# A change to a kernel

A Trainium2 kernel in raw Bass. Each change is traced through the code before it is run; then its result is given, and at the end why.

## The inputs

From the reference program:

~~~python
kernel_name = 'mk_seq_preln_d1_jaxref_r4_29c9e0'
_drawn_inputs = setup_inputs
def setup_inputs(seed: int=0):
    np.random.seed(seed)
    _w = jnp.asarray
    def _L0_attn_setup():
        import jax, jax.numpy as jnp
        import numpy as np
        NUM_HEADS = 16
        def _l2_normalize_complex(z):
            n = jnp.sqrt(jnp.sum(jnp.abs(z) ** 2, axis=-1, keepdims=True))
            return z / n
        key = jax.random.key(seed)
        k1, k2, k3, k4 = jax.random.split(key, 4)
        B, S, D = (4, 1024, 512)
        scale = 1.0 / np.sqrt(D)
        return {'x': jax.random.normal(k1, (B, S, D), dtype=jnp.float32), 'W_q': jax.random.normal(k2, (D, D), dtype=jnp.float32) * scale, 'W_kv': jax.random.normal(k3, (D, D), dtype=jnp.float32) * scale, 'W_o': jax.random.normal(k4, (D, D), dtype=jnp.float32) * scale}
    _L0_attn_in = _L0_attn_setup()
    def _L0_ffn_setup():
        import jax, jax.numpy as jnp
        import numpy as np
        B, S, H, I = (1, 64, 512, 1536)
        def _quantized_matmul(x, w, scale):
            wq = w.astype(jnp.float8_e4m3fn).astype(x.dtype)
            y = jnp.einsum('bsi,io->bso', x, wq)
            return y * scale
        key = jax.random.key(seed)
        ks = jax.random.split(key, 7)
        return {'x': jax.random.normal(ks[0], (B, S, H), dtype=jnp.float32), 'gate_w': jax.random.normal(ks[1], (H, I), dtype=jnp.float32) * 0.02, 'up_w': jax.random.normal(ks[2], (H, I), dtype=jnp.float32) * 0.02, 'down_w': jax.random.normal(ks[3], (I, H), dtype=jnp.float32) * 0.02, 'gate_scale': jax.random.uniform(ks[4], (I,), dtype=jnp.float32, minval=0.5, maxval=1.5), 'up_scale': jax.random.uniform(ks[5], (I,), dtype=jnp.float32, minval=0.5, maxval=1.5), 'down_scale': jax.random.uniform(ks[6], (H,), dtype=jnp.float32, minval=0.5, maxval=1.5)}
    _L0_ffn_in = _L0_ffn_setup()
    _d = {'L0_attn_x': _L0_attn_in['x'], 'L0_attn_W_q': _L0_attn_in['W_q'], 'L0_attn_W_kv': _L0_attn_in['W_kv'], 'L0_attn_W_o': _L0_attn_in['W_o'], 'L0_ffn_gate_w': _L0_ffn_in['gate_w'], 'L0_ffn_up_w': _L0_ffn_in['up_w'], 'L0_ffn_down_w': _L0_ffn_in['down_w'], 'L0_ffn_gate_scale': _L0_ffn_in['gate_scale'], 'L0_ffn_up_scale': _L0_ffn_in['up_scale'], 'L0_ffn_down_scale': _L0_ffn_in['down_scale']}
    _x0 = _d['L0_attn_x']
    _d['L0_attn_x'] = jax.random.normal(jax.random.fold_in(jax.random.key(seed), 1), (4, 512, 512), dtype=_x0.dtype)
    del _x0
    return _d
def setup_inputs(seed=0):
    import zlib
    import numpy as np
    out = dict(_drawn_inputs(seed))
    spreads = {}
    factors = {}
    for name, (base, spread) in spreads.items():
        noise = np.random.default_rng([zlib.crc32(name.encode()), seed]).standard_normal(out[name].shape)
        drawn = base * np.exp(spread * noise) if base else spread * noise
        out[name] = jnp.asarray(drawn.astype(out[name].dtype))
    for name, factor in factors.items():
        out[name] = (out[name] * factor).astype(out[name].dtype)
    return out
~~~

## The kernel

This version passes the check below.

~~~python
import numpy as np
import concourse.bass as bass
from concourse import mybir
from contextlib import ExitStack
F32 = mybir.dt.float32
F32R = mybir.dt.float32r
F16 = mybir.dt.float16
BF16 = mybir.dt.bfloat16
U16 = mybir.dt.uint16
ALU = mybir.AluOpType
ACT = mybir.ActivationFunctionType
AX = mybir.AxisListType
P = 128
NB = 4
NT = 4
KT = 4
D = 512
NI = 12
NH = 16
HD = 32
EPS = 1e-5
def constants():
    n = np.arange(HD)[:, None]
    j = np.arange(16)[None, :]
    ang = 2.0 * np.pi * n * j / HD
    alt = np.where(n[:, 0] % 2 == 0, 1.0, -1.0)
    fre, fim = np.sqrt(2.0) * np.cos(ang), -np.sqrt(2.0) * np.sin(ang)
    fre[:, 0], fim[:, 0] = 1.0, alt
    ire, iim = np.cos(ang) / HD, -np.sin(ang) / HD
    ire[:, 0], iim[:, 0] = 1.0 / HD, alt / HD
    fwd = np.zeros((P, 2, 64))
    inv = np.zeros((P, 2, 2, P))
    for h in range(4):
        r = slice(HD * h, HD * h + HD)
        fwd[r, 0, 16 * h:16 * h + 16] = fre
        fwd[r, 1, 16 * h:16 * h + 16] = fim
        for par in range(2):
            c = 16 * (4 * par + h)
            inv[r, par, 0, c:c + 16] = ire
            inv[r, par, 1, c:c + 16] = iim
    ident = np.eye(P)
    tri = np.triu(np.ones((P, P)))
    ones = np.ones((P, P))
    return (np.concatenate([fwd.reshape(P, -1), ident], 1).astype(np.float32),
            np.concatenate([inv.reshape(P, -1), tri, ones], 1).astype(np.float32))
class Line:
    def __init__(self, sem):
        self.sem, self.n, self.q = sem, 0, []
    def do(self, fn, *after, mark=True):
        self.q.append((fn, after, mark))
        if mark:
            self.n += 1
        return (self.sem, self.n)
    def run(self, eng):
        for fn, after, mark in self.q:
            for sem, value in after:
                eng.wait_ge(sem, value)
            ins = fn(eng)
            if mark:
                ins.then_inc(self.sem, 1)
def build(nc, x, xT, w_q, w_kv, woT, gate_w, up_w, down_w, gs_d, us_d, ds_d, cst_d, cst2_d, out):
    ctx = ExitStack()
    with ctx:
        def sb(name, shape, dt):
            return ctx.enter_context(nc.sbuf_tensor(name, shape, dt))
        def sem(name):
            return ctx.enter_context(nc.semaphore(name))
        cst = sb("cst", [P, 256], F32)
        gu = sb("gu", [P, 3, 8, 512], F16)
        dw = sb("dw", [P, NI, 512], F32R)
        wf = sb("wf", [P, 2, 2, KT, 512], F32R)
        wo = sb("wo", [P, 2, KT, 512], F32R)
        xTr = sb("xTr", [P, 2, 512], F32)
        xTs = sb("xTs", [P, 2, KT, 512], F32R)
        qk = sb("qk", [P, NT, 2, 512], F32)
        ks = sb("ks", [P, 2, NT, 512], F16)
        tu = sb("tu", [P, 2, 512], F32)
        pT = sb("pT", [P, 2, 512], F32R)
        h = sb("h", [P, 2, NT, 512], F32)
        hT = sb("hT", [P, 2, 2, KT, 512], F16)
        fu = sb("fu", [P, 2, 2, 512], F32R)
        sl = sb("sl", [P, 2, 512], F32)
        ff = sb("ff", [P, 2, 512], F32)
        ds = sb("ds", [P, 512], F32)
        gs = sb("gs", [P, NI], F32)
        us = sb("us", [P, NI], F32)
        tr16 = sb("tr16", [P, 2, P], F16)
        mq = sb("mq", [P, 3, 512], BF16)
        bst = sb("bst", [P, 8, 6], F32)
        mv1 = sb("mv1", [P, NT, 2], F32)
        mv2 = sb("mv2", [P, NT, 2], F32)
        S = sb("S", [P, NT, 32], F32)
        E, Q, y0, ya, yy = (sb(n, [P, NT, 33], F32) for n in ("E", "Q", "y0", "ya", "yy"))
        rv = sb("rv", [P, NT], F32)
        sc = sb("sc", [P, NT, 32], F32)
        E2 = sb("E2", [P, 5, NT], F32)
        wst = sb("wst", [P, 8, 6], F32)
        wmv = sb("wmv", [P, 8, 2], F32)
        fwd = cst[:, 0:128].rearrange("p (a c) -> p a c", a=2)
        ident = cst[:, 128:256]
        cst2 = sl[:, :, :].rearrange("p a n -> p (a n)")[:, 0:768]
        inv = cst2[:, 0:512].rearrange("p (a c) -> p a c", a=4)
        stage = hT[:, 1, :, :, :].rearrange("p a k n -> p (a k n)").bitcast(F32).rearrange("p (s n) -> p s n", s=4)
        raw = [hT[:, 0, :, :, :].rearrange("p a k n -> p (a k n)").bitcast(F32).rearrange("p (s n) -> p s n", s=4),
               gu[:, 1, :, :].rearrange("p k n -> p (k n)").bitcast(F32).rearrange("p (s n) -> p s n", s=4)]
        woR = gu[:, 2, :, :].rearrange("p k n -> p (k n)").bitcast(F32).rearrange("p (s n) -> p s n", s=4)
        def bank(name):
            return ctx.enter_context(nc.psum_tensor(name, [P, 512], F32))
        bd = [bank(f"bd{i}") for i in range(NT)]
        bg, bu = bank("bg"), bank("bu")
        ba = [bank("ba0"), bank("ba1")] + [bg, bu] + bd
        pe, act, dve, pool = (Line(sem(n)) for n in ("s_pe", "s_act", "s_dve", "s_pool"))
        sp = Line(sem("s_sp"))
        sent = {}
        def dma(dst, src, name, *after):
            if name not in sent:
                sent[name] = [sem("d_" + name), 0]
            s = sent[name]
            s[1] += 16
            sp.do(lambda e: e.dma_start(dst, src).then_inc(s[0], 16), *after, mark=False)
            return (s[0], s[1])
        a_free = [[] for _ in ba]
        a_next, a_banks = [0], [8]
        def a_bank():
            i = a_next[0] % a_banks[0]
            a_next[0] += 1
            return i
        xtr_free = [[], []]
        xts_read = []
        t_xts = {}
        t_xtr = {}
        def load_xT(b, k):
            slot = k % 2
            src = xT[P * k:P * k + P, D * b:D * b + D]
            if b == 0:
                t_xtr[b, k] = dma(h[:, 1, k, :], src, f"x1{k}")
            else:
                t_xtr[b, k] = dma(xTr[:, slot, :], src, f"xtr{slot}", *xtr_free[slot])
        def split_xT(b, k, on=pool):
            src = h[:, 1, k, :] if b == 0 else xTr[:, k % 2, :]
            hi = act.do(lambda e: e.activation(xTs[:, 0, k, :], src, ACT.Copy), t_xtr[b, k], *xts_read)
            lo = on.do(lambda e: e.tensor_tensor(xTs[:, 1, k, :], src, xTs[:, 0, k, :].bitcast(F32), ALU.subtract), hi)
            if b == 0:
                h_free[1].append([hi, lo])
            else:
                xtr_free[k % 2] = [hi, lo]
            t_xts[b, k] = lo
        t_x = {}
        h_free = [[], []]
        t_mv1 = {}
        mv1_read = []
        def load_x(b):
            for t in range(NT):
                after = h_free[b % 2][t] if h_free[b % 2] else ()
                t_x[b, t] = dma(h[:, b % 2, t, :], x[D * b + P * t:D * b + P * t + P, :], f"x{b % 2}{t}", *after)
        def stats1(b, t):
            st = dve.do(lambda e: e.bn_stats(bst[:, t, :], h[:, b % 2, t, :]), t_x[b, t])
            t_mv1[b, t] = dve.do(lambda e: e.bn_aggr(mv1[:, t, :], bst[:, t, :]), st)
        qk_free = {}
        t_S = {}
        t_qk = {}
        sq_free = [[], []]
        t_sq = {}
        def round_one(b):
            if b == 0:
                rnd(pool)
                expo()
        def qk_piece(b, t):
            for w in range(2):
                qk_mm(b, t, w)
                qk_sum(b, t, w)
                round_one(b - 1)
        def qk_mm(b, t, w):
            i = a_bank()
            first = True
            for k in range(KT):
                for part_x, part_w in ((0, 0), (0, 1), (1, 0)):
                    after = a_free[i] if first else []
                    if part_x == part_w:
                        after = after + [t_xts[b, k], t_wf[w, k]]
                    last = k == KT - 1 and part_x == 1
                    pe_t = pe.do(lambda e, w=w, k=k, part_x=part_x, part_w=part_w, first=first, last=last, i=i: e.matmul(
                        ba[i][:, :], xTs[:, part_x, k, P * t:P * t + P], wf[:, w, part_w, k, :],
                        start=first, stop=last), *after, mark=last)
                    first = False
            t_sq[b, t, w] = act.do(lambda e, i=i, w=w: e.activation(tu[:, w, :], ba[i][:, :], ACT.Square), pe_t, *sq_free[w])
            cp = act.do(lambda e, i=i, w=w: e.activation(qk[:, t, w, :], ba[i][:, :], ACT.Copy),
                        *qk_free.get((t, w), []))
            a_free[i] = [cp]
            t_qk[b, t, w] = cp
            if t == NT - 1:
                xts_read[:] = [pe_t]
        def qk_sum(b, t, w):
            v = tu[:, w, :].rearrange("p (a c j) -> p c a j", a=2, c=NH)
            red = dve.do(lambda e: e.tensor_reduce(S[:, t, NH * w:NH * w + NH], v, AX.XY, ALU.add), t_sq[b, t, w])
            sq_free[w] = [red]
            t_S[b, t] = red
        def refined_rsqrt(e_ap, q_ap, y_ap, a_ap, out_ap, ready, meanwhile=lambda: None):
            sq = act.do(lambda e: e.activation(q_ap, e_ap, ACT.Sqrt), ready)
            meanwhile()
            r = dve.do(lambda e: e.reciprocal(y_ap, q_ap), sq)
            a = dve.do(lambda e: e.scalar_tensor_tensor(out=a_ap, in0=y_ap, scalar=-0.5, in1=y_ap,
                                                        op0=ALU.mult, op1=ALU.mult), r)
            b = dve.do(lambda e: e.tensor_tensor(a_ap, a_ap, e_ap, ALU.mult), a)
            return dve.do(lambda e: e.scalar_tensor_tensor(out=out_ap, in0=a_ap, scalar=1.5, in1=y_ap,
                                                           op0=ALU.add, op1=ALU.mult), b)
        t_sc = {}
        def norm_piece(b, ts, meanwhile=lambda: None):
            g = slice(ts[0], ts[-1] + 1)
            n = len(ts)
            ve = dve.do(lambda e: e.tensor_scalar(E[:, g, 0], mv1[:, g, 1], EPS, None, ALU.add), t_mv1[b, ts[-1]])
            r = dve.do(lambda e: e.reciprocal(rv[:, g], E[:, g, 0]), ve)
            ss = dve.do(lambda e: e.tensor_tensor(E[:, g, 1:33], S[:, g, :], rv[:, g].unsqueeze(2).broadcast_to([P, n, 32]),
                                                  ALU.mult), r, t_S[b, ts[-1]])
            y = refined_rsqrt(E[:, g, :], Q[:, g, :], y0[:, g, :], ya[:, g, :], yy[:, g, :], ss, meanwhile)
            m = dve.do(lambda e: e.tensor_tensor(sc[:, g, :], yy[:, g, 1:33], yy[:, g, 0:1].broadcast_to([P, n, 32]),
                                                 ALU.mult), y)
            for t in ts:
                t_sc[b, t] = m
        t_qn = {}
        t_ks = {}
        ks_free = {}
        def head_scale(t, w):
            return sc[:, t, NH * w:NH * w + NH].unsqueeze(1).unsqueeze(3).broadcast_to([P, 2, NH, 16])
        def split_heads(ap):
            return ap.rearrange("p (a c j) -> p a c j", a=2, c=NH)
        def scale_kv(b, t):
            kn = dve.do(lambda e: e.tensor_tensor(split_heads(qk[:, t, 1, :]), split_heads(qk[:, t, 1, :]),
                                                  head_scale(t, 1), ALU.mult), t_sc[b, t], t_qk[b, t, 1])
            hi = act.do(lambda e: e.activation(ks[:, 0, t, :], qk[:, t, 1, :], ACT.Copy), kn, *ks_free.get(t, []))
            t_ks[b, t] = pool.do(lambda e: e.tensor_tensor(ks[:, 1, t, :], qk[:, t, 1, :], ks[:, 0, t, :], ALU.subtract), hi)
        def scale_q(b, t, on=dve):
            t_qn[b, t] = on.do(lambda e: e.tensor_tensor(split_heads(qk[:, t, 0, :]), split_heads(qk[:, t, 0, :]),
                                                         head_scale(t, 0), ALU.mult), t_sc[b, t], t_qk[b, t, 0])
        t_p = {}
        tu_free = [[], []]
        t_c = {}
        def tri_piece(b, t):
            tri_mm(b, t)
            product(b, t)
        def tri_mm(b, t):
            i = a_bank()
            for s in range(t + 1):
                for part in range(2):
                    first, last = s == 0 and part == 0, s == t and part == 1
                    c = pe.do(lambda e, s=s, part=part, first=first, last=last: e.matmul(
                        ba[i][:, :], tr16[:, 0 if s == t else 1, :], ks[:, part, s, :], start=first, stop=last),
                        *(([*a_free[i]] + [t_ks[b, t], t_tr16]) if first else []), mark=last)
            if t == NT - 1:
                for s in range(NT):
                    ks_free[s] = [c]
            t_c[b, t] = (i, c)
        def product(b, t):
            i, c = t_c[b, t]
            qn = qk[:, t, 0, :]
            own = b > 0 or t == 2
            buf = tu if own else ff
            T, U = buf[:, 0, :], buf[:, 1, :]
            tt = dve.do(lambda e: e.tensor_tensor(T, qn, ba[i][:, :], ALU.mult), c, t_qn[b, t],
                        *tu_free[own], *(sq_free[0] + sq_free[1] if own else []))
            dve.do(lambda e: e.tensor_tensor(U[:, 0:256], qn[:, 0:256], ba[i][:, 256:512], ALU.mult))
            u = dve.do(lambda e: e.tensor_tensor(U[:, 256:512], qn[:, 256:512], ba[i][:, 0:256], ALU.mult))
            a_free[i] = [u]
            r = pool.do(lambda e: e.tensor_tensor(qn[:, 0:256], T[:, 0:256], T[:, 256:512], ALU.subtract), u)
            m = pool.do(lambda e: e.tensor_tensor(qn[:, 256:512], U[:, 0:256], U[:, 256:512], ALU.add))
            z = pool.do(lambda e: e.tensor_copy(split_heads(qn)[:, :, :, 0], split_heads(T)[:, :, :, 0]), r, m)
            tu_free[own] = [z]
            if own:
                sq_free[:] = [[z], [z]]
            t_p[b, t] = z
        pTs = [pT[:, :, :], fu[:, 0, :, :], fu[:, 1, :, :]]
        pT_free = [[], [], []]
        pT_next, pT_bufs = [0], [3]
        pT_at = {}
        t_pT = {}
        def pt_piece(b, t):
            i = a_bank()
            for j in range(KT):
                tp = pe.do(lambda e, j=j: e.transpose(ba[i][:, P * j:P * j + P], qk[:, t, 0, P * j:P * j + P], ident),
                           *([*a_free[i], t_p[b, t]] if j == 0 else []), mark=j == KT - 1)
            qk_free[t, 0] = [tp]
            n = pT_next[0] % pT_bufs[0]
            pT_next[0] += 1
            pT_at[b, t] = n
            dst = pTs[n]
            hi = act.do(lambda e: e.activation(dst[:, 0, :], ba[i][:, :], ACT.Copy), tp, *pT_free[n])
            lo = dve.do(lambda e: e.tensor_tensor(dst[:, 1, :], ba[i][:, :], dst[:, 0, :].bitcast(F32), ALU.subtract), hi)
            a_free[i] = [lo]
            t_pT[b, t] = lo
        t_h = {}
        t_mv2 = {}
        def o_piece(b, t):
            i = a_bank()
            first = True
            src = pTs[pT_at[b, t]]
            for j in range(KT):
                for part_p, part_w in ((0, 0), (0, 1), (1, 0)):
                    last = j == KT - 1 and part_p == 1
                    o = pe.do(lambda e, j=j, part_p=part_p, part_w=part_w, first=first, last=last: e.matmul(
                        ba[i][:, :], src[:, part_p, P * j:P * j + P], wo[:, part_w, j, :], start=first, stop=last),
                        *(([*a_free[i], t_pT[b, t]] + t_wo) if first else []), mark=last)
                    first = False
            pT_free[pT_at[b, t]] = [o]
            hh = h[:, b % 2, t, :]
            t_h[b, t] = dve.do(lambda e: e.tensor_tensor(hh, ba[i][:, :], hh, ALU.add), o, t_x[b, t])
            a_free[i] = [t_h[b, t]]
            st = dve.do(lambda e: e.bn_stats(bst[:, 4 + t, :], hh), t_h[b, t])
            t_mv2[b, t] = dve.do(lambda e: e.bn_aggr(mv2[:, t, :], bst[:, 4 + t, :]), st)
        t_r2 = {}
        def ln2_piece(b, ts, meanwhile=lambda: None):
            g = slice(ts[0], ts[-1] + 1)
            ve = dve.do(lambda e: e.tensor_scalar(E2[:, 0, g], mv2[:, g, 1], EPS, None, ALU.add), t_mv2[b, ts[-1]])
            r = refined_rsqrt(E2[:, 0, g], E2[:, 1, g], E2[:, 2, g], E2[:, 3, g], E2[:, 4, g], ve, meanwhile)
            for t in ts:
                t_r2[b, t] = r
        t_hT = {}
        hT_free = [[], []]
        t_hn = {}
        def hn_piece(b, t):
            hn = qk[:, t, 1, :]
            t_hn[b, t] = dve.do(lambda e: e.tensor_scalar(hn, h[:, b % 2, t, :], mv2[:, t, 0:1], E2[:, 4, t:t + 1],
                                                          ALU.subtract, ALU.mult), t_r2[b, t], t_ks[b, t])
        def ht_piece(b, t):
            i = a_bank()
            for k in range(KT):
                tp = pe.do(lambda e, k=k: e.transpose(ba[i][:, P * k:P * k + P], qk[:, t, 1, P * k:P * k + P], ident),
                           *([*a_free[i], t_hn[b, t]] if k == 0 else []), mark=k == KT - 1)
            qk_free[t, 1] = [tp]
            src = ba[i][:, :].rearrange("p (k n) -> p k n", k=KT)
            hi_ap = hT[:, b % 2, 0, :, P * t:P * t + P]
            lo_ap = hT[:, b % 2, 1, :, P * t:P * t + P]
            hi = act.do(lambda e: e.activation(hi_ap, src, ACT.Copy), tp, *hT_free[b % 2])
            lo = dve.do(lambda e: e.tensor_tensor(lo_ap, src, hi_ap, ALU.subtract), hi)
            a_free[i] = [lo]
            t_hT[b, t] = lo
        t_silu = {}
        t_f = {}
        ff_free = [[], []]
        ff_next = [0]
        pending = []
        g_free, u_free = [], []
        fu_free = [[], []]
        t_fu = {}
        def gu_piece(b, i):
            nonlocal g_free, u_free
            c, col = i // 4, P * (i % 4)
            n = b * NI + i
            for w, bk, free in ((0, bg, g_free), (1, bu, u_free)):
                for k in range(KT):
                    for part in range(2):
                        first, last = k == 0 and part == 0, k == KT - 1 and part == 1
                        m = pe.do(lambda e, w=w, bk=bk, k=k, part=part, first=first, last=last: e.matmul(
                            bk[:, :], gu[:, c, 4 * w + k, col:col + P], hT[:, b % 2, part, k, :], start=first, stop=last),
                            *((free + [t_hT[b, t] for t in range(NT)] + t_gu[c]) if first else []), mark=last)
                if w == 0:
                    tg = m
                else:
                    tu_ = m
            if i == NI - 1:
                hT_free[b % 2] = [tu_]
            s = sl[:, n % 2, :]
            r = ff_next[0] % 2
            ff_next[0] += 1
            f = ff[:, r, :]
            si = act.do(lambda e: e.activation(s, bg[:, :], ACT.Silu, scale=gs[:, i:i + 1]), tg, t_sc_load,
                        *([t_f[n - 2]] if n >= 2 else wo_raw_read))
            g_free = [si]
            t_f[n] = dve.do(lambda e: e.scalar_tensor_tensor(out=f, in0=bu[:, :], scalar=us[:, i:i + 1], in1=s,
                                                             op0=ALU.mult, op1=ALU.mult), tu_, si, *ff_free[r])
            u_free = [t_f[n]]
            pending.append((n, r, f))
        def split_f():
            n, r, f = pending.pop()
            hi = act.do(lambda e: e.activation(fu[:, n % 2, 0, :], f, ACT.Copy), t_f[n], *fu_free[n % 2])
            lo = dve.do(lambda e: e.tensor_tensor(fu[:, n % 2, 1, :], f, fu[:, n % 2, 0, :].bitcast(F32), ALU.subtract), hi)
            ff_free[r] = [hi, lo]
            t_fu[n] = lo
        d_free = [[] for _ in range(NT)]
        t_d = {}
        def d_piece(b, i):
            n = b * NI + i
            for t in range(NT):
                for part in range(2):
                    t_d[t] = pe.do(lambda e, t=t, part=part: e.matmul(
                        bd[t][:, :], fu[:, n % 2, part, P * t:P * t + P], dw[:, i, :],
                        start=i == 0 and part == 0, stop=i == NI - 1 and part == 1),
                        *((([t_fu[n]] + t_dw[i]) if t == 0 else []) + (d_free[t] if i == 0 else []) if part == 0 else []),
                        mark=part == 1)
            fu_free[n % 2] = [t_d[NT - 1]]
        def fin_piece(b):
            freed = []
            for t in range(NT):
                r = ff_next[0] % 2
                ff_next[0] += 1
                y = ff[:, r, :]
                hh = h[:, b % 2, t, :]
                m = dve.do(lambda e, t=t, y=y: e.tensor_tensor(y, bd[t][:, :], ds[:, :], ALU.mult), t_d[t], t_sc_load, *ff_free[r])
                d_free[t] = [m]
                on = dve if b == NB - 1 else pool
                a = on.do(lambda e, y=y, hh=hh: e.tensor_tensor(hh, y, hh, ALU.add), m)
                ff_free[r] = [a]
                freed.append([dma(out[D * b + P * t:D * b + P * t + P, :], hh, f"o{b % 2}{t}", a)])
            h_free[b % 2] = freed
        chunks = []
        for c in range(3):
            for w, src in ((0, gate_w), (1, up_w)):
                for k in range(KT):
                    chunks.append((src[P * k:P * k + P, 512 * c:512 * c + 512], gu[:, c, 4 * w + k, :], c, None))
            for i in range(4 * c, 4 * c + 4):
                chunks.append((down_w[P * i:P * i + P, :], dw[:, i, :], c, i))
        t_gu = {c: [] for c in range(3)}
        t_dw = {}
        st_free = [[] for _ in range(4)]
        t_st = {}
        mq_free = [[], [], []]
        def load_chunk(n):
            t_st[n] = dma(stage[:, n % 4, :], chunks[n][0], f"st{n % 4}", *st_free[n % 4])
        MQ = 3
        e_next, r_next = [0], [0]
        t_e = {}
        def expo(count=1):
            for _ in range(count):
                n = e_next[0]
                if n == len(chunks):
                    return
                assert n < r_next[0] + MQ
                e_next[0] += 1
                m = mq[:, n % MQ, :]
                top = stage[:, n % 4, :].bitcast(U16).rearrange("p (n t) -> p n t", t=2)[:, :, 1]
                x = dve.do(lambda e, m=m, top=top: e.tensor_scalar(m.bitcast(U16), top, 0x7F80, 0x0040,
                                                                   ALU.bitwise_and, ALU.bitwise_or),
                           t_st[n], *mq_free[n % MQ])
                t_e[n] = dve.do(lambda e, m=m: e.tensor_scalar(m, m, 1.5 * 2.0 ** -6, 2.0 ** 20, ALU.max, ALU.mult), x)
        def rnd(*on):
            for eng in on:
                n = r_next[0]
                if n == len(chunks):
                    return
                r_next[0] += 1
                _, dst, c, i = chunks[n]
                w, m = stage[:, n % 4, :], mq[:, n % MQ, :]
                after = wo_raw_read if (i is None and c == 2) else raw_read[1] if (i is None and c == 1) else []
                a = eng.do(lambda e, w=w, m=m: e.tensor_tensor(w, w, m, ALU.add), t_e[n])
                b = eng.do(lambda e, w=w, m=m, dst=dst: e.tensor_tensor(dst, w, m, ALU.subtract), a, *after)
                mq_free[n % MQ] = [b]
                st_free[n % 4] = [b]
                if i is None:
                    t_gu[c].append(b)
                else:
                    t_dw[i] = [b]
                if n + 4 < len(chunks):
                    load_chunk(n + 4)
                else:
                    hT_free[1].append(b)
        t_raw = {}
        for w, src in ((0, w_q), (1, w_kv)):
            for f in range(KT):
                t_raw[w, f] = dma(raw[w][:, f, :], src[P * f:P * f + P, :], f"raw{w}{f}")
            if w == 0:
                t_cst = dma(cst[:, :], cst_d, "cst")
        for k in range(KT):
            load_xT(0, k)
        load_chunk(0)
        load_chunk(1)
        t_cst2 = dma(cst2, cst2_d, "cst2")
        load_x(0)
        load_chunk(2)
        load_chunk(3)
        t_woR = dma(woR, woT.rearrange("(f p) n -> p f n", p=P), "woR")
        load_xT(1, 0)
        load_xT(1, 1)
        dma(gs[:, :], gs_d, "sc")
        dma(us[:, :], us_d, "sc")
        t_sc_load = dma(ds[:, :], ds_d.rearrange("(a n) -> a n", a=1).broadcast_to([P, D]), "sc")
        t_wf = {}
        raw_read = [[], []]
        wo_raw_read = []
        def center():
            js = [(w, f, KT * w + f) for w in range(2) for f in range(KT)]
            st, ag, out = {}, {}, ([], [])
            for step in range(len(js) + 2):
                if step < len(js):
                    w, f, j = js[step]
                    st[j] = dve.do(lambda e, w=w, f=f, j=j: e.bn_stats(wst[:, j, :], raw[w][:, f, :]), t_raw[w, f])
                if 1 <= step <= len(js):
                    j = step - 1
                    ag[j] = dve.do(lambda e, j=j: e.bn_aggr(wmv[:, j, :], wst[:, j, :]), st[j])
                if 2 <= step:
                    w, f, j = js[step - 2]
                    if w == 0:
                        ng = dve.do(lambda e, j=j: e.tensor_scalar(wmv[:, j, 1:2], wmv[:, j, 0:1], -1.0, None, ALU.mult), ag[j])
                        out[w].append(act.do(lambda e, f=f, j=j: e.activation(raw[0][:, f, :], raw[0][:, f, :], ACT.Identity,
                                                                              bias=wmv[:, j, 1:2]), ng))
                    else:
                        out[w].append(dve.do(lambda e, f=f, j=j: e.tensor_scalar(raw[1][:, f, :], raw[1][:, f, :], wmv[:, j, 0:1],
                                                                                 None, ALU.subtract), ag[j]))
            return out
        def transform(w, t_c):
            at = [a_bank() for _ in range(KT)]
            done = {}
            for f in range(KT):
                for k, i in enumerate(at):
                    view = ba[i][:, :].rearrange("p (a n) -> p a n", a=2)
                    done[k] = pe.do(lambda e, f=f, view=view, k=k: e.matmul(
                        view[:, :, 64 * f:64 * f + 64], raw[w][:, f, P * k:P * k + P], fwd, start=True, stop=True),
                        *(a_free[i] + [t_cst] if f == 0 else []), *([t_c[f]] if k == 0 else []), mark=f == KT - 1)
            raw_read[w] = [done[KT - 1]]
            return at, done
        def split_wf(w, at, done):
            for k, i in enumerate(at):
                hi = act.do(lambda e, i=i, k=k: e.activation(wf[:, w, 0, k, :], ba[i][:, :], ACT.Copy), done[k])
                lo = dve.do(lambda e, i=i, k=k: e.tensor_tensor(wf[:, w, 1, k, :], ba[i][:, :],
                                                                wf[:, w, 0, k, :].bitcast(F32), ALU.subtract), hi)
                a_free[i] = [lo]
                t_wf[w, k] = lo
        t_wo = []
        def transform_o():
            for j in range(KT):
                part, half = j // 2, j % 2
                i = a_bank()
                for par in range(2):
                    m = pe.do(lambda e, i=i, par=par, part=part, half=half: e.matmul(
                        ba[i][:, :], inv[:, 2 * par + part, :], woR[:, 2 * half + par, :], start=par == 0, stop=par == 1),
                        *(a_free[i] + [t_woR, t_cst2] if par == 0 else []), mark=par == 1)
                hi = act.do(lambda e, i=i, j=j: e.activation(wo[:, 0, j, :], ba[i][:, :], ACT.Copy), m)
                lo = dve.do(lambda e, i=i, j=j: e.tensor_tensor(wo[:, 1, j, :], ba[i][:, :],
                                                                wo[:, 0, j, :].bitcast(F32), ALU.subtract), hi)
                a_free[i] = [lo]
                t_wo[:] = [lo]
                wo_raw_read[:] = [m]
        one = dve.do(lambda e: e.memset(Q[:, 0, 0:1], 1.0))
        act.do(lambda e: e.activation(Q[:, 0, 1:2], Q[:, 0, 0:1], ACT.Sqrt), one)
        t_c0, t_c1 = center()
        wf0 = transform(0, t_c0)
        split_xT(0, 0)
        split_xT(0, 1)
        split_xT(0, 2, dve)
        split_xT(0, 3, dve)
        split_wf(0, *wf0)
        wf1 = transform(1, t_c1)
        expo(2)
        split_wf(1, *wf1)
        hT_free[0] = raw_read[0]
        rnd(pool)
        expo()
        rnd(pool)
        qk_mm(0, 0, 0)
        qk_mm(0, 0, 1)
        qk_sum(0, 0, 0)
        qk_sum(0, 0, 1)
        t_tr16 = act.do(lambda e: e.activation(tr16[:, :, :], cst2[:, 512:768].rearrange("p (a n) -> p a n", a=2), ACT.Copy),
                        t_cst2)
        qk_mm(0, 1, 0)
        qk_mm(0, 1, 1)
        for t in range(NT):
            stats1(0, t)
        expo(2)
        rnd(pool, pool)
        qk_sum(0, 1, 0)
        qk_sum(0, 1, 1)
        norm_piece(0, [0, 1], lambda: expo(2))
        rnd(pool, pool)
        qk_mm(0, 2, 0)
        qk_mm(0, 2, 1)
        scale_kv(0, 0)
        scale_kv(0, 1)
        qk_sum(0, 2, 0)
        qk_sum(0, 2, 1)
        qk_mm(0, 3, 0)
        qk_mm(0, 3, 1)
        scale_q(0, 0)
        scale_q(0, 1)
        expo(1)
        qk_sum(0, 3, 0)
        qk_sum(0, 3, 1)
        split_xT(1, 0)
        split_xT(1, 1)
        load_xT(1, 2)
        load_xT(1, 3)
        tri_mm(0, 0)
        tri_mm(0, 1)
        norm_piece(0, [2, 3], lambda: product(0, 0))
        scale_kv(0, 2)
        scale_kv(0, 3)
        product(0, 1)
        scale_q(0, 2)
        scale_q(0, 3)
        load_x(1)
        transform_o()
        pt_piece(0, 0)
        tri_mm(0, 2)
        product(0, 2)
        pt_piece(0, 1)
        tri_mm(0, 3)
        product(0, 3)
        o_piece(0, 0)
        pt_piece(0, 2)
        o_piece(0, 1)
        pt_piece(0, 3)
        ln2_piece(0, [0, 1], lambda: expo(1))
        split_xT(1, 2)
        split_xT(1, 3)
        hn_piece(0, 0)
        hn_piece(0, 1)
        rnd(pool, pool)
        o_piece(0, 2)
        o_piece(0, 3)
        ln2_piece(0, [2, 3], lambda: expo(1))
        hn_piece(0, 2)
        hn_piece(0, 3)
        ht_piece(0, 0)
        ht_piece(0, 1)
        rnd(pool)
        qk_mm(1, 0, 0)
        ht_piece(0, 2)
        ht_piece(0, 3)
        qk_mm(1, 0, 1)
        expo()
        rnd(pool)
        qk_sum(1, 0, 0)
        expo()
        rnd(pool)
        qk_sum(1, 0, 1)
        expo()
        rnd(pool)
        expo()
        a_banks[0] = 2
        pT_bufs[0] = 1
        fu_free[:] = pT_free[1:]
        g_free, u_free = a_free[2], a_free[3]
        for t in range(NT):
            d_free[t] = a_free[4 + t]
            ff_free[t % 2] = tu_free[0]
        def before_d(b, slot):
            if slot in (0, 1) and (b, slot) != (1, 0):
                qk_piece(b, slot)
            if slot == 2:
                qk_piece(b, 3)
            if 6 <= slot <= 9:
                o_piece(b, slot - 6)
            if 5 <= slot <= 8:
                pt_piece(b, slot - 5)
            if slot == 3:
                scale_kv(b, 0)
            if 4 <= slot <= 7:
                tri_piece(b, slot - 4)
            if slot == 10:
                ht_piece(b, 0)
                ht_piece(b, 1)
            if slot == 11:
                ht_piece(b, 3)
        def behind_d(b, slot):
            if slot == 1:
                qk_piece(b, 2)
                for t in range(NT):
                    stats1(b, t)
                    if t == 1:
                        round_one(b - 1)
            if slot == 2:
                norm_piece(b, range(NT))
            if slot == 3:
                scale_kv(b, 1)
                scale_q(b, 0)
                scale_kv(b, 2)
                scale_kv(b, 3)
            if slot == 4:
                for t in range(1, NT):
                    scale_q(b, t)
            if slot == 9:
                ln2_piece(b, range(NT))
                for t in range(NT):
                    hn_piece(b, t)
            if slot == 10:
                ht_piece(b, 2)
        for b in range(NB):
            for i in range(NI):
                gu_piece(b, i)
                if i < 4:
                    round_one(b)
                if b + 1 < NB:
                    before_d(b + 1, i)
                if (b, i) != (0, 0):
                    d_piece(*divmod(b * NI + i - 1, NI))
                split_f()
                if i not in (2, 3):
                    round_one(b)
                if b + 1 < NB:
                    behind_d(b + 1, i)
                if i == 0 and b > 0:
                    fin_piece(b - 1)
                    if b + 1 < NB:
                        load_x(b + 1)
                if b + 2 < NB:
                    if i == 4:
                        load_xT(b + 2, 0)
                        load_xT(b + 2, 1)
                    if 6 <= i < 10:
                        split_xT(b + 2, i - 6)
                        if i < 8:
                            load_xT(b + 2, i - 4)
                if i > 2:
                    round_one(b)
        d_piece(NB - 1, NI - 1)
        fin_piece(NB - 1)
        for name, s in sent.items():
            if name[0] == "o":
                sp.do(lambda e: e.nop(), (s[0], s[1]), mark=False)
        with nc.Block() as block:
            @block.sync
            def _(e):
                sp.run(e)
            @block.tensor
            def _(e):
                pe.run(e)
            @block.scalar
            def _(e):
                act.run(e)
            @block.vector
            def _(e):
                dve.run(e)
            @block.gpsimd
            def _(e):
                pool.run(e)
def kernel(L0_attn_x, L0_attn_W_q, L0_attn_W_kv, L0_attn_W_o, L0_ffn_gate_w, L0_ffn_up_w, L0_ffn_down_w,
           L0_ffn_gate_scale, L0_ffn_up_scale, L0_ffn_down_scale):
    import concourse.bacc as bacc
    from concourse.bass_utils import run_bass_kernel_spmd
    x = np.ascontiguousarray(np.asarray(L0_attn_x).reshape(NB * D, D))
    cst, cst2 = constants()
    arrays = {
        "x": x,
        "xT": np.ascontiguousarray(x.T),
        "w_q": np.ascontiguousarray(L0_attn_W_q),
        "w_kv": np.ascontiguousarray(L0_attn_W_kv),
        "woT": np.ascontiguousarray(np.asarray(L0_attn_W_o).T),
        "gate_w": np.ascontiguousarray(L0_ffn_gate_w),
        "up_w": np.ascontiguousarray(L0_ffn_up_w),
        "down_w": np.ascontiguousarray(L0_ffn_down_w),
        "gs": np.ascontiguousarray(np.asarray(L0_ffn_gate_scale).reshape(NI, P).T),
        "us": np.ascontiguousarray(np.asarray(L0_ffn_up_scale).reshape(NI, P).T),
        "ds": np.ascontiguousarray(L0_ffn_down_scale),
        "cst": cst,
        "cst2": cst2,
    }
    nc = bacc.Bacc("TRN2", target_bir_lowering=False, num_devices=1)
    args = [nc.dram_tensor(n + "_dram", a.shape, mybir.dt.from_np(a.dtype), kind="ExternalInput").ap()
            for n, a in arrays.items()]
    out = nc.dram_tensor("out_dram", (NB * D, D), F32, kind="ExternalOutput").ap()
    build(nc, *args, out)
    r = run_bass_kernel_spmd(nc, [{n + "_dram": a for n, a in arrays.items()}], core_ids=[0])
    return r.results[0]["out_dram"].reshape(NB, D, D)
~~~

## The check

Each version is built for the chip and then run in the instruction-level simulator with its race detector on. The run must end, and the outputs must be finite and agree with the reference within bounds. A version can fail by a data race, a semaphore race, a deadlock, NaN or inf, wrong values, a read of memory that it has not written, or a refusal by the build. The simulator fills memory that was never written with NaN and refuses most reads of bytes that still belong to an earlier tile.

## Change 1, to the kernel above

~~~diff
--- before.py
+++ after.py
@@ -112,12 +112,12 @@
         pe, act, dve, pool = (Line(sem(n)) for n in ("s_pe", "s_act", "s_dve", "s_pool"))
         sp = Line(sem("s_sp"))
         sent = {}
-        def dma(dst, src, name, *after):
+        def dma(dst, src, name, *after, on=None):
             if name not in sent:
                 sent[name] = [sem("d_" + name), 0]
             s = sent[name]
             s[1] += 16
-            sp.do(lambda e: e.dma_start(dst, src).then_inc(s[0], 16), *after, mark=False)
+            (on or sp).do(lambda e: e.dma_start(dst, src).then_inc(s[0], 16), *after, mark=False)
             return (s[0], s[1])
         a_free = [[] for _ in ba]
         a_next, a_banks = [0], [8]
@@ -224,10 +224,20 @@
             return sc[:, t, NH * w:NH * w + NH].unsqueeze(1).unsqueeze(3).broadcast_to([P, 2, NH, 16])
         def split_heads(ap):
             return ap.rearrange("p (a c j) -> p a c j", a=2, c=NH)
+        t_kn = {}
+        t_carry = {}
         def scale_kv(b, t):
             kn = dve.do(lambda e: e.tensor_tensor(split_heads(qk[:, t, 1, :]), split_heads(qk[:, t, 1, :]),
                                                   head_scale(t, 1), ALU.mult), t_sc[b, t], t_qk[b, t, 1])
-            hi = act.do(lambda e: e.activation(ks[:, 0, t, :], qk[:, t, 1, :], ACT.Copy), kn, *ks_free.get(t, []))
+            t_kn[b, t] = kn
+            if b == 0 or t == 0:
+                split_kv(b, t)
+        def split_kv(b, t):
+            ready = t_kn[b, t]
+            if (b, t) in t_carry:
+                ready = pool.do(lambda e: e.tensor_tensor(qk[0:1, t, 1, :], qk[0:1, t, 1, :], qk[0:1, t - 1, 1, :], ALU.add),
+                                ready, t_carry[b, t])
+            hi = act.do(lambda e: e.activation(ks[:, 0, t, :], qk[:, t, 1, :], ACT.Copy), ready, *ks_free.get(t, []))
             t_ks[b, t] = pool.do(lambda e: e.tensor_tensor(ks[:, 1, t, :], qk[:, t, 1, :], ks[:, 0, t, :], ALU.subtract), hi)
         def scale_q(b, t, on=dve):
             t_qn[b, t] = on.do(lambda e: e.tensor_tensor(split_heads(qk[:, t, 0, :]), split_heads(qk[:, t, 0, :]),
@@ -235,21 +245,28 @@
         t_p = {}
         tu_free = [[], []]
         t_c = {}
+        t_read = {}
         def tri_piece(b, t):
             tri_mm(b, t)
             product(b, t)
         def tri_mm(b, t):
             i = a_bank()
-            for s in range(t + 1):
+            tiles = range(t + 1) if b == 0 else (t,)
+            for s in tiles:
                 for part in range(2):
-                    first, last = s == 0 and part == 0, s == t and part == 1
+                    first, last = s == tiles[0] and part == 0, s == t and part == 1
                     c = pe.do(lambda e, s=s, part=part, first=first, last=last: e.matmul(
                         ba[i][:, :], tr16[:, 0 if s == t else 1, :], ks[:, part, s, :], start=first, stop=last),
                         *(([*a_free[i]] + [t_ks[b, t], t_tr16]) if first else []), mark=last)
-            if t == NT - 1:
-                for s in range(NT):
+            if b > 0 or t == NT - 1:
+                for s in tiles:
                     ks_free[s] = [c]
             t_c[b, t] = (i, c)
+            t_read[b, t] = []
+            if b > 0 and t < NT - 1:
+                row = act.do(lambda e: e.activation(qk[96:128, t, 1, :], ba[i][96:128, :], ACT.Copy), c)
+                t_read[b, t] = [row]
+                t_carry[b, t + 1] = dma(qk[0:1, t, 1, :], qk[127:128, t, 1, :], "carry", row, on=act)
         def product(b, t):
             i, c = t_c[b, t]
             qn = qk[:, t, 0, :]
@@ -260,7 +277,7 @@
                         *tu_free[own], *(sq_free[0] + sq_free[1] if own else []))
             dve.do(lambda e: e.tensor_tensor(U[:, 0:256], qn[:, 0:256], ba[i][:, 256:512], ALU.mult))
             u = dve.do(lambda e: e.tensor_tensor(U[:, 256:512], qn[:, 256:512], ba[i][:, 0:256], ALU.mult))
-            a_free[i] = [u]
+            a_free[i] = [u] + t_read[b, t]
             r = pool.do(lambda e: e.tensor_tensor(qn[:, 0:256], T[:, 0:256], T[:, 256:512], ALU.subtract), u)
             m = pool.do(lambda e: e.tensor_tensor(qn[:, 256:512], U[:, 0:256], U[:, 256:512], ALU.add))
             z = pool.do(lambda e: e.tensor_copy(split_heads(qn)[:, :, :, 0], split_heads(T)[:, :, :, 0]), r, m)
@@ -319,7 +336,7 @@
         def hn_piece(b, t):
             hn = qk[:, t, 1, :]
             t_hn[b, t] = dve.do(lambda e: e.tensor_scalar(hn, h[:, b % 2, t, :], mv2[:, t, 0:1], E2[:, 4, t:t + 1],
-                                                          ALU.subtract, ALU.mult), t_r2[b, t], t_ks[b, t])
+                                                          ALU.subtract, ALU.mult), t_r2[b, t], t_ks[b, NT - 1])
         def ht_piece(b, t):
             i = a_bank()
             for k in range(KT):
@@ -369,38 +386,48 @@
                                                              op0=ALU.mult, op1=ALU.mult), tu_, si, *ff_free[r])
             u_free = [t_f[n]]
             pending.append((n, r, f))
+        def fu_at(n):
+            return (pT[:, :, :], pT_free[0]) if n == NB * NI - 1 else (fu[:, n % 2, :, :], fu_free[n % 2])
         def split_f():
             n, r, f = pending.pop()
-            hi = act.do(lambda e: e.activation(fu[:, n % 2, 0, :], f, ACT.Copy), t_f[n], *fu_free[n % 2])
-            lo = dve.do(lambda e: e.tensor_tensor(fu[:, n % 2, 1, :], f, fu[:, n % 2, 0, :].bitcast(F32), ALU.subtract), hi)
+            dst, free = fu_at(n)
+            hi = act.do(lambda e: e.activation(dst[:, 0, :], f, ACT.Copy), t_f[n], *free)
+            lo = dve.do(lambda e: e.tensor_tensor(dst[:, 1, :], f, dst[:, 0, :].bitcast(F32), ALU.subtract), hi)
             ff_free[r] = [hi, lo]
             t_fu[n] = lo
         d_free = [[] for _ in range(NT)]
         t_d = {}
         def d_piece(b, i):
+            for t in range(NT):
+                d_tile(b, i, t)
+            fu_free[i % 2] = [t_d[NT - 1]]
+        def d_tile(b, i, t):
             n = b * NI + i
+            src = fu_at(n)[0]
+            for part in range(2):
+                t_d[t] = pe.do(lambda e, part=part: e.matmul(
+                    bd[t][:, :], src[:, part, P * t:P * t + P], dw[:, i, :],
+                    start=i == 0 and part == 0, stop=i == NI - 1 and part == 1),
+                    *([t_fu[n]] + t_dw[i] + (d_free[t] if i == 0 else []) if part == 0 else []), mark=part == 1)
+        t_y = {}
+        def fin_scale(b, t):
+            r = ff_next[0] % 2
+            ff_next[0] += 1
+            y = ff[:, r, :]
+            m = dve.do(lambda e: e.tensor_tensor(y, bd[t][:, :], ds[:, :], ALU.mult), t_d[t], t_sc_load, *ff_free[r])
+            d_free[t] = [m]
+            t_y[b, t] = (r, y, m)
+        def fin_add(b, t, on):
+            r, y, m = t_y[b, t]
+            hh = h[:, b % 2, t, :]
+            a = on.do(lambda e: e.tensor_tensor(hh, y, hh, ALU.add), m)
+            ff_free[r] = [a]
+            h_free[b % 2][t:t + 1] = [[dma(out[D * b + P * t:D * b + P * t + P, :], hh, f"o{b % 2}{t}", a)]]
+        def fin_piece(b):
+            h_free[b % 2] = [[] for _ in range(NT)]
             for t in range(NT):
-                for part in range(2):
-                    t_d[t] = pe.do(lambda e, t=t, part=part: e.matmul(
-                        bd[t][:, :], fu[:, n % 2, part, P * t:P * t + P], dw[:, i, :],
-                        start=i == 0 and part == 0, stop=i == NI - 1 and part == 1),
-                        *((([t_fu[n]] + t_dw[i]) if t == 0 else []) + (d_free[t] if i == 0 else []) if part == 0 else []),
-                        mark=part == 1)
-            fu_free[n % 2] = [t_d[NT - 1]]
-        def fin_piece(b):
-            freed = []
-            for t in range(NT):
-                r = ff_next[0] % 2
-                ff_next[0] += 1
-                y = ff[:, r, :]
-                hh = h[:, b % 2, t, :]
-                m = dve.do(lambda e, t=t, y=y: e.tensor_tensor(y, bd[t][:, :], ds[:, :], ALU.mult), t_d[t], t_sc_load, *ff_free[r])
-                d_free[t] = [m]
-                on = dve if b == NB - 1 else pool
-                a = on.do(lambda e, y=y, hh=hh: e.tensor_tensor(hh, y, hh, ALU.add), m)
-                ff_free[r] = [a]
-                freed.append([dma(out[D * b + P * t:D * b + P * t + P, :], hh, f"o{b % 2}{t}", a)])
-            h_free[b % 2] = freed
+                fin_scale(b, t)
+                fin_add(b, t, pool)
         chunks = []
         for c in range(3):
             for w, src in ((0, gate_w), (1, up_w)):
@@ -642,8 +669,8 @@
                 pt_piece(b, slot - 5)
             if slot == 3:
                 scale_kv(b, 0)
-            if 4 <= slot <= 7:
-                tri_piece(b, slot - 4)
+            if slot == 4:
+                tri_piece(b, 0)
             if slot == 10:
                 ht_piece(b, 0)
                 ht_piece(b, 1)
@@ -666,6 +693,8 @@
             if slot == 4:
                 for t in range(1, NT):
                     scale_q(b, t)
+            if 5 <= slot <= 7:
+                tri_piece(b, slot - 4)
             if slot == 9:
                 ln2_piece(b, range(NT))
                 for t in range(NT):
@@ -677,9 +706,11 @@
                 gu_piece(b, i)
                 if i < 4:
                     round_one(b)
+                if b + 1 < NB and 5 <= i <= 7:
+                    split_kv(b + 1, i - 4)
                 if b + 1 < NB:
                     before_d(b + 1, i)
-                if (b, i) != (0, 0):
+                if (b, i) not in ((0, 0), (NB - 1, NI - 1)):
                     d_piece(*divmod(b * NI + i - 1, NI))
                 split_f()
                 if i not in (2, 3):
@@ -700,8 +731,18 @@
                             load_xT(b + 2, i - 4)
                 if i > 2:
                     round_one(b)
-        d_piece(NB - 1, NI - 1)
-        fin_piece(NB - 1)
+        b = NB - 1
+        for t, i in ((0, NI - 2), (1, NI - 2), (2, NI - 2), (3, NI - 2), (0, NI - 1), (1, NI - 1), (2, NI - 1), (3, NI - 1)):
+            d_tile(b, i, t)
+        h_free[b % 2] = [[] for _ in range(NT)]
+        fin_scale(b, 0)
+        fin_add(b, 0, pool)
+        fin_scale(b, 1)
+        fin_add(b, 1, pool)
+        fin_scale(b, 2)
+        fin_add(b, 2, dve)
+        fin_scale(b, 3)
+        fin_add(b, 3, dve)
         for name, s in sent.items():
             if name[0] == "o":
                 sp.do(lambda e: e.nop(), (s[0], s[1]), mark=False)
~~~

### Trace

1. Hunks in order.
- `dma` gains `on=None`, so a DMA can go on another `Line`.
- `scale_kv` is cut in two: the scale on `qk[:, t, 1, :]`, and `split_kv`, which writes `ks` and may first add a carry row into `qk[0:1, t, 1, :]` on Pool.
- `tri_mm` uses only tile `t` for b > 0, copies PSUM partitions 96:128 to `qk[96:128, t, 1, :]`, and sends row 127 to row 0 under semaphore `d_carry`.
- `product` adds `t_read` to `a_free[i]`.
- `hn_piece` waits on `t_ks[b, NT - 1]`.
- `fu_at` sends n = 47 to `pT`. `d_piece` is split into `d_tile`, and `fin_piece` into `fin_scale` and `fin_add`.
- `tri_piece` for t = 1..3 moves to `behind_d` slots 5..7, and `split_kv` runs at i = 5..7. The tail of the last batch is rewritten.

2. DMA helper. The lambda does its own `then_inc(s[0], 16)`, and `mark=False` keeps `Line.run` from adding a second increment. ACT is an HWDGE issuer and the dtypes match (F32 to F32). `row` goes in as a wait, so the ACT queue waits for `s_act` to reach the copy's own value before it issues. That value comes from a completed engine instruction, so the source bytes have landed.

3. Is the carry arithmetic right? `tr16[:, 0]` holds triu ones used as lhsT, so output row m is the sum of rows 0..m. With b = 1, t = 0, row 127 is the tile total. It lands in `qk[0:1, 0, 1, :]`, and `split_kv(1, 1)` adds it to row 0 of tile 1. Every output row of tile 1 includes row 0, hence the carry. Row 127 of tile 1 is then the total of tiles 0 and 1. For t = 3 no carry leaves. The next batch's t = 0 has no `t_carry` key, so it starts clean. The carried row is split into two fp16 parts, which leaves about 22 bits, and sums over 384 rows of normalized values are far from fp16's limit.

4. Flags. `tiles = (t,)` gives `first` at part 0 and `last` at part 1. `start` is set once, and the first matmul carries the waits on `a_free[i]` and `t_ks[b, t]`. For b = 0 `tiles[0]` is 0, as before.

5. Are all dictionary keys present when used? Slot 3 before: `scale_kv(b, 0)` also splits. Slot 3 behind: kn for t = 1..3 and `scale_q(b, 0)`. Slot 4 before: `tri_piece(b, 0)` sets `t_carry[b, 1]`; behind, `scale_q` 1..3. At i = 5, `split_kv(b, 1)`, then `pt_piece(b, 0)`, and behind, `tri_piece(b, 1)`, which sets `t_carry[b, 2]`. At i = 6, `split_kv(b, 2)`, `o_piece(b, 0)`, `pt_piece(b, 1)` (its `t_p` set at slot 5), `tri_piece(b, 2)`. At i = 7, `split_kv(b, 3)`, `pt_piece(b, 2)`, `tri_piece(b, 3)`. At slot 8, `pt_piece(b, 3)` finds `t_p[b, 3]`. Nothing is read before it is set.

6. Deadlock? Every wait names a token already made in emission order, and each queue keeps that order, so emission order is a valid execution order. The SP tail nops wait only on `o` DMAs, which are queued earlier. No cycle.

7. `qk[:, t, 1, :]` hazards. `row` writes 96:128 after `c`. `c` needs `t_ks[b, t]`, the Pool subtraction, which itself waited for `hi`, so both readers of the old bytes are done. The DMA then overwrites row 0, whose readers were those two as well. The Pool add for t + 1 reads that row after `t_carry`. It also waits on kn of its own tile. `hi` waits on the Pool add, and through it on kn for the other 127 partitions.

8. Does `hn_piece` overwrite a carry still in use? It waits on `t_ks[b, 3]`. That comes after the Pool add of tile 3, which waited for the carry of tile 2, which follows the tile 2 row and, through `t_ks[b, 2]`, the earlier ones. The changed wait covers all four tiles. For b = 0, `t_ks[0, 3]` exists before the first `hn_piece`.

9. `ks` reuse. For b > 0 `ks_free[t] = [c]` of tile t alone, and no other tile's matmul reads it. For b = 1 the value is still the last b = 0 matmul, which read every tile.

10. Can `d_carry` be met by different increments? Nine DMAs raise it to 144. DMA (b, t + 1) is issued after `row(b, t+1)`, after `c`, after `t_ks[b, t+1]`, after Pool's wait for DMA (b, t). Across batches, (b + 1, 0) follows `t_ks[b+1, 0]`, which Pool runs after the add for (b, 3). One DMA is in flight at a time.

11. PSUM. `row` (ACT) reads `ba[i][96:128, :]` after `c`. `tt` (DVE) reads `ba[i][:, :]` after `c`, `t_qn`, `tu_free` and `sq_free`. No wait orders `row` against `tt` or the two U products. They are two reads, so no value depends on the order. The PSUM page of the Trainium skill says, however, that ScalarE and VectorE reads of one bank and quadrant at once raise a collision on the chip. The other ACT/DVE pairs on one bank (`hi` then `lo`) are ordered, so this is a new kind of overlap here. Whether the simulator's detector reports two reads is not shown. This stays open as the main risk. Bank reuse is closed by `a_free[i] = [u] + t_read[b, t]`.

12. Operand rules. ACT starts at partition 96 with 32 partitions on both sides. The Pool add has all operands in SBUF on partition 0. The DMA moves one 2 KiB row within the tensor. All are legal.

13. `fu_at(47)`: `pT_free[0]` is the last matmul of `o_piece(3, 3)`, emitted during b = 2, and `pT_bufs` is 1, so slot 0 is the right list. `pT` is F32R, as `fu` is. Split 46 writes `fu[:, 0]` after d 44. `d_piece(3, 9)` is the last inside the loop; the tail runs tiles of i = 10 then i = 11, so each of the 48 blocks is used once. `fu_free[i % 2]` equals n % 2, since NI = 12 is even.

14. `d_tile`: the conditional covers the whole wait list, with `t_fu`, `t_dw` and `d_free[t]` at part 0. `stop` comes at i = 11, part 1. `fin_scale(b, t)` waits on the newest `t_d[t]`, which is from i = 11.

15. `fin_piece` empties `h_free` and fills each slot through slice assignment. `load_x(b + 1)` afterwards sees four lists with the output DMA's token. In the tail `ff_free[r]` is updated by each `fin_add` before the second-next `fin_scale`, so the alternating slots are guarded on Pool and on DVE.

16. Weighing. Data, semaphore, ordering and range questions close. The riskiest new access is the ACT read of PSUM partitions 96:128 beside DVE's reads. The write-side hazard is closed by the `a_free[i]` line, while the read pair is unordered. Since both accesses only read, a pass is the likelier forecast, with a bank conflict report as the alternative.

Verdict before the run: it passes the check (chance of passing: 69 in 100).

### Result

The version failed with a data race.

~~~text
PsumBankConflict: PSUM bank conflict (core 0): DVE READ(ba0) and the earlier Activation READ(ba0) both use PSUM bank 6, partitions 96-127, and nothing orders them: the earlier instruction is Activation instruction #86 and engine DVE is only synchronized with Activation instructions through #85.
Prior Instruction I-4528 : ACT Activation wait:S[s_pe]>=67 out=[dt.float32@qk_set+393728:[[4096, 32], [1, 512]]] in=[dt.float32@ba0_set+49152:[[512, 32], [1, 512]], 0, 1, 0] func=ActivationFunctionType.Copy  update:S[s_act]++1
Current Instruction I-5604 : DVE TensorTensor wait:S[s_dve]>=196 out=[dt.float32@tu_set:[[1024, 128], [1, 512]]] in=[dt.float32@qk_set:[[4096, 128], [1, 512]], dt.float32@ba0_set:[[512, 128], [1, 512]]] op=AluOpType.mult  update:S[s_dve]++1
~~~

## Trying a fix

Step 11 found this: Activation #86, the carry copy `row`, reads partitions 96-127 of `ba0`, bank 6, unordered against the DVE multiply `tt`, synchronized only through #85. `tt` must wait for `row`; making `row` wait for `u` would delay the carry chain behind the product.

~~~diff
--- before.py
+++ after.py
@@ -274,5 +274,5 @@
             buf = tu if own else ff
             T, U = buf[:, 0, :], buf[:, 1, :]
-            tt = dve.do(lambda e: e.tensor_tensor(T, qn, ba[i][:, :], ALU.mult), c, t_qn[b, t],
+            tt = dve.do(lambda e: e.tensor_tensor(T, qn, ba[i][:, :], ALU.mult), c, *t_read[b, t], t_qn[b, t],
                         *tu_free[own], *(sq_free[0] + sq_free[1] if own else []))
             dve.do(lambda e: e.tensor_tensor(U[:, 0:256], qn[:, 0:256], ba[i][:, 256:512], ALU.mult))
~~~

`tri_mm` fills `t_read[b, t]` before `product` reads it, and the two `U` products follow `tt` on the DVE queue, so all three reads come after `row`. `row` is emitted earlier and waits only for `c`, so no cycle arises. Banks `bg`, `bu` and `bd` have one reading engine each. The remaining risk is a second fault in the carry DMA or the rewritten tail that the first report hid; the trace of those holds. Chance of passing: 88 in 100.

The patched version passed the check.

The run confirms that `*t_read[b, t]` in the waits of `tt` cures the fault; the patched version was not run on a chip. It gives up the overlap of the carry copy with the product's reads. A wait of `row` on `u` is another place, with `row` emitted after `product`. "Banks `bg`, `bu` and `bd` have one reading engine each" is false for the whole kernel: `ba` holds them too, and while `a_banks[0]` is 8 `split_wf` and `pt_piece` can read them on both engines, where `lo` waits for `hi`. It holds once `a_banks[0] = 2`.

## Why change 1 failed

The PSUM page of the Trainium skill gives the rule: two different engines on one bank and quadrant have to be ordered, even when both only read. Before the change DVE alone read the product bank, in queue order.

A chip would be harmed if the two reads overlap: the page measured ScalarE-read with VectorE-read raising `PSUM_COLLISION`, status 1004, with mostly wrong data for the readers. In the failing version nothing kept them apart; this was not run on a chip.

The trace in hindsight. Step 11 found the exact pair and then let it go: "They are two reads, so no value depends on the order." That is false by the PSUM page, which the step itself cites: colliding readers mostly get wrong data. The step also left "Whether the simulator's detector reports two reads is not shown" open; the first run answers it. It had rightly noted that `hi` then `lo` are ordered: in `pt_piece` and `ht_piece`, `lo` waits on `hi` because it reads what `hi` wrote, and that wait also keeps their two reads of the bank apart. The new pair has no such data dependency, so it needed a wait of its own. Step 16 repeated the error by weighing an unordered pair below a pass.

Step 11's other half holds: `[u] + t_read[b, t]` guards the next user of the bank and never orders `tt`. In the patched version `[u]` alone would suffice there, since `u` follows `tt` and so `row`. Steps 10 and 13 hold: three batches with three carries of 16 each make 144, and the loop's guards leave blocks 46 and 47 to the tail.

To carry over. When a change adds a second engine's read of a PSUM bank, check for an order between the two readers themselves on every shared 32-partition quadrant. A wait of both on the producing matmul, or of the bank's next writer on both, does not order them.
